# A change to a kernel

A Trainium2 kernel in Tile for eight cores. Each change is traced through the code before it is run; then its result is given, and at the end why.

## The inputs

From the reference program:

~~~python
kernel_name = 'mk_flamingo_gated_d1_seqx_r4_a90fb8'
~~~

The reference program's inputs, by name, type and shape, before any split over the cores:

~~~text
x: bfloat16 [2, 1024, 256]
ctx_1024: bfloat16 [2, 77, 256]
g_xattn: bfloat16 [1]
g_ffn: bfloat16 [1]
L0_xattn_Wq: bfloat16 [256, 256]
L0_xattn_bq: bfloat16 [256]
L0_xattn_Wk: bfloat16 [256, 256]
L0_xattn_bk: bfloat16 [256]
L0_xattn_Wv: bfloat16 [256, 256]
L0_xattn_bv: bfloat16 [256]
L0_xattn_Wo: bfloat16 [256, 256]
L0_xattn_bo: bfloat16 [256]
L0_ffn_Wg: bfloat16 [256, 8]
L0_ffn_W1: bfloat16 [8, 256, 512]
L0_ffn_W2: bfloat16 [8, 256, 512]
L0_ffn_W3: bfloat16 [8, 512, 256]
~~~

## The kernel

This version passes the check below.

~~~python
import concourse.bass as bass
from concourse import mybir
from concourse.libnrt import PhysicalAddress, get_dma_mask_from_physical, logical_to_physical_core_id
from concourse.kernels.custom_comms.operand import DstId, remote_transfer
F32, F16, BF = mybir.dt.float32, mybir.dt.float16, mybir.dt.bfloat16
ACT = mybir.ActivationFunctionType
ALU = mybir.AluOpType
AX = mybir.AxisListType
def input_shard_spec():
    return {
        "x": ("core_a", ("core_b", "hbm"), None),
        "ctx_1024": ("core_a", None, None),
    }
def phys(lg, parity):
    return logical_to_physical_core_id(lg, parity, trn_type="TRN2")
def kernel(tc, ins, outs):
    nc = tc.nc
    out = outs[0]
    x, ctx = ins["x"], ins["ctx_1024"]
    S = 77
    I = lambda n: ins["L0_" + n]
    mm = nc.tensor.matmul
    TK = [slice(0, 128), slice(128, 256)]
    SP = 80
    with (
        tc.sbuf_pool(name="sb", bufs=1) as sb,
        tc.sbuf_pool(name="wk", bufs=2) as wk,
        tc.psum_pool(name="ps", bufs=6) as psp,
        tc.psum_pool(name="pa", bufs=1) as psa,
        tc.manual_schedule(engines={mybir.EngineType.PE, mybir.EngineType.Activation, mybir.EngineType.DVE, mybir.EngineType.Pool}),
    ):
        def dummies(n):
            for _ in range(n):
                mm(warm[:, 0:128], lhsT=wz[:], rhs=wz[:], start=True, stop=True)
        def bank(dt=F32, n=512):
            return psp.tile([128, n], dt, tag="b", name="b")
        x_sb = sb.tile([128, 2, 256], BF, name="x_sb")
        ctx_sb = sb.tile([S, 256], BF, name="ctx_sb")
        Wk = sb.tile([128, 2, 256], BF, name="Wk_")
        Wv = sb.tile([128, 2, 256], BF, name="Wv_")
        Wq = sb.tile([128, 2, 256], BF, name="Wq_")
        Wo = sb.tile([128, 2, 256], BF, name="Wo_")
        Wg = sb.tile([128, 2, 8], BF, name="Wg_")
        bqk = sb.tile([4, 128], BF, name="bqk")
        bvo = sb.tile([128, 2, 256], BF, name="bvo")
        gts = sb.tile([128, 2], BF, name="gts")
        W1 = sb.tile([128, 8, 2, 512], BF, name="W1_")
        W2 = sb.tile([128, 8, 2, 512], BF, name="W2_")
        W3 = sb.tile([128, 8, 4, 256], BF, name="W3_")
        kc = lambda w: w.rearrange("(c p) n -> p c n", p=128)
        nc.sync.dma_start(out=x_sb[:], in_=x[0].rearrange("(t p) d -> p t d", t=2))
        nc.scalar.dma_start(out=ctx_sb[:], in_=ctx[0])
        nc.sync.dma_start(out=Wk[:], in_=kc(I("xattn_Wk")[:, :]))
        nc.scalar.dma_start(out=bqk[2:4, :], in_=I("xattn_bk")[:].rearrange("(c p) -> c p", p=128))
        nc.sync.dma_start(out=Wq[:], in_=kc(I("xattn_Wq")[:, :]))
        nc.scalar.dma_start(out=bqk[0:2, :], in_=I("xattn_bq")[:].rearrange("(c p) -> c p", p=128))
        nc.scalar.preload_act_table_set("natural_log_exp_and_others")
        nc.sync.dma_start(out=Wv[:], in_=kc(I("xattn_Wv")[:, :]))
        idh = sb.tile([128, 128], F16, name="idh")
        tri = sb.tile([128, 128], F16, name="tri")
        ones = sb.tile([128, 128], F16, name="ones")
        hm8 = sb.tile([128, 8], F16, name="hm8")
        hm = sb.tile([128, 8, SP], F16, name="hm")
        wz = sb.tile([128, 128], F16, name="wz")
        ioti = sb.tile([128, 256], mybir.dt.int32, name="ioti")
        iotr = sb.tile([128, 256], F16, name="iotr")
        iotpi = sb.tile([128, 2], mybir.dt.int32, name="iotpi")
        iotp = sb.tile([128, 2], F32, name="iotp")
        epsc = sb.tile([128, 1], F32, name="epsc")
        Va = sb.tile([S, 16, 17], F16, name="Va")
        nc.vector.memset(wz[:], 0.0)
        nc.vector.memset(ones[:], 1.0)
        nc.vector.memset(hm8[:], 0.25)
        nc.vector.memset(epsc[:], 1e-5)
        nc.vector.memset(Va[:], 1.0)
        nc.gpsimd.affine_select(out=idh[:], in_=ones[:], compare_op=ALU.is_equal, fill=0.0, base=0,
                                pattern=[[-1, 128]], channel_multiplier=1)
        nc.gpsimd.affine_select(out=hm8[:], in_=hm8[:], compare_op=ALU.is_ge, fill=0.0, base=0,
                                pattern=[[-16, 8]], channel_multiplier=1)
        nc.gpsimd.affine_select(out=hm8[:], in_=hm8[:], compare_op=ALU.is_ge, fill=0.0, base=15,
                                pattern=[[16, 8]], channel_multiplier=-1)
        nc.vector.tensor_copy(hm[:], hm8[:].unsqueeze(2).to_broadcast([128, 8, SP]))
        nc.gpsimd.dma_start(out=bvo[:, 0, :], in_=I("xattn_bv")[:].partition_broadcast(128))
        nc.gpsimd.dma_start(out=bvo[:, 1, :], in_=I("xattn_bo")[:].partition_broadcast(128))
        nc.gpsimd.dma_start(out=gts[:, 0:1], in_=ins["g_xattn"][:].partition_broadcast(128))
        nc.gpsimd.dma_start(out=gts[:, 1:2], in_=ins["g_ffn"][:].partition_broadcast(128))
        nc.gpsimd.affine_select(out=tri[:], in_=ones[:], compare_op=ALU.is_ge, fill=0.0, base=0,
                                pattern=[[1, 128]], channel_multiplier=-1)
        nc.gpsimd.iota(ioti[:], pattern=[[1, 256]], base=1, channel_multiplier=0)
        nc.gpsimd.iota(iotpi[:], pattern=[[128, 2]], base=1, channel_multiplier=1)
        nc.gpsimd.tensor_copy(iotr[:], ioti[:])
        nc.gpsimd.tensor_copy(iotp[:], iotpi[:])
        nc.sync.dma_start(out=Wo[:], in_=kc(I("xattn_Wo")[:, :]))
        nc.sync.dma_start(out=Wg[:], in_=kc(I("ffn_Wg")[:, :]))
        for e in range(8):
            nc.sync.dma_start(out=W1[:, e], in_=kc(I("ffn_W1")[e]))
            nc.sync.dma_start(out=W2[:, e], in_=kc(I("ffn_W2")[e]))
            nc.sync.dma_start(out=W3[:, e], in_=kc(I("ffn_W3")[e]))
        warm = psa.tile([128, 512], F32, name="warm")
        dummies(17)
        st = sb.tile([128, 4, 6], F32, name="st")
        mv = sb.tile([128, 4, 2], F32, name="mv")
        rs = sb.tile([128, 4], F32, name="rs")
        def stats(i, src):
            nc.vector.bn_stats(st[:, i, :], src)
            nc.vector.bn_aggr(mv[:, i, :], st[:, i, :])
        def rstd(i):
            nc.scalar.activation(rs[:, i:i + 1], mv[:, i, 1:2], ACT.Ln, bias=epsc[:])
            nc.scalar.activation(rs[:, i:i + 1], rs[:, i:i + 1], ACT.Exp, scale=-0.5)
        def norm(i, src, dst):
            nc.vector.tensor_scalar(dst, src, mv[:, i, 0:1], rs[:, i:i + 1], ALU.subtract, ALU.mult)
        xn = sb.tile([128, 2, 256], F16, name="xn")
        xnT = sb.tile([128, 2, 2, 128], F16, name="xnT")
        qT = sb.tile([128, 2, 2, 128], F16, name="qT")
        cT = sb.tile([128, 2, S], F16, name="cT")
        bqkT = sb.tile([128, 4], F32, name="bqkT")
        kt = sb.tile([128, 2, SP], F16, name="kt")
        Kbd = sb.tile([128, 2, 8, SP], F16, name="Kbd")
        nm_ = sb.tile([128, 2, 16], BF, name="nm_")
        x1 = sb.tile([128, 2, 256], F16, name="x1")
        x1T = sb.tile([128, 2, 2, 128], F16, name="x1T")
        PT = sb.tile([S, 2, 16, 128], F16, name="PT")
        tg = sb.tile([128, 2], F32, name="tg")
        yn = sb.tile([128, 2, 256], F16, name="yn")
        w = sb.tile([128, 2, 8], F16, name="w")
        def xT(t):
            p = bank()
            for c in range(2):
                mm(p[:, c * 128:(c + 1) * 128], lhsT=xn[:, t, c * 128:(c + 1) * 128], rhs=idh[:], start=True, stop=True)
            nc.scalar.activation(xnT[:, t].rearrange("p c n -> p (c n)"), p[:, 0:256], ACT.Identity)
        def Q(t):
            p = bank()
            for m in range(2):
                for c in range(2):
                    mm(p[:, m * 128:(m + 1) * 128], lhsT=Wq[:, c, m * 128:(m + 1) * 128], rhs=xnT[:, t, c, :], start=c == 0, stop=c == 1)
            nc.scalar.activation(qT[:, t, 0, :], p[:, 0:128], ACT.Identity, bias=bqkT[:, 0:1])
            nc.vector.tensor_scalar(qT[:, t, 1, :], p[:, 128:256], bqkT[:, 1:2], None, ALU.add)
        def smax(t, g):
            p = bank()
            m, h0 = g // 2, (g % 2) * 4
            mm(p[:, 0:4 * S].rearrange("p (h k) -> p h k", k=S), lhsT=qT[:, t, m, :], rhs=Kbd[:, m, h0:h0 + 4, 0:S], start=True, stop=True)
            nc.vector.tensor_reduce(
                nm_[:, t, 4 * g:4 * g + 4], p[:, 0:4 * S].rearrange("p (h k) -> p h k", k=S), AX.X, ALU.max, negate=True)
        def probs(t, g):
            p = bank()
            m, h0 = g // 2, (g % 2) * 4
            for j in range(4):
                h = 4 * g + j
                sl = slice(j * 128, (j + 1) * 128)
                mm(p[:S, sl], lhsT=Kbd[:, m, h0 + j, 0:S], rhs=qT[:, t, m, :], start=True, stop=False)
                mm(p[:S, sl], lhsT=nm_[:, t, h:h + 1].to_broadcast([128, S]), rhs=idh[:], start=False, stop=True)
            nc.scalar.activation(PT[:, t, 4 * g:4 * g + 4, :].rearrange("p h k -> p (h k)"), p[:S, :], ACT.Exp)
        def av_mm(t, g, av):
            for j in range(4):
                h = 4 * g + j
                mm(av[:, h * 17:(h + 1) * 17], lhsT=PT[:, t, h, :], rhs=Va[:, h, :], start=True, stop=True)
        def o_part(t, av):
            av3 = av[:, 0:272].rearrange("p (h d) -> p h d", d=17)
            rc = wk.tile([128, 16], F32, name="rc")
            nc.vector.reciprocal(rc[:], av3[:, :, 16])
            o = wk.tile([128, 256], F16, name="o")
            nc.vector.tensor_tensor(out=o[:].rearrange("p (h d) -> p h d", d=16), in0=av3[:, :, 0:16],
                                    in1=rc[:].unsqueeze(2).to_broadcast([128, 16, 16]), op=ALU.mult)
            return o
        def evac(eng, dst, src):
            if eng == "a":
                nc.scalar.activation(dst, src, ACT.Identity)
            else:
                nc.vector.tensor_copy(dst, src)
        def wo_part(t, o, eng):
            pt = bank()
            for c in range(2):
                mm(pt[:, c * 128:(c + 1) * 128], lhsT=o[:, c * 128:(c + 1) * 128], rhs=idh[:], start=True, stop=True)
            oT = wk.tile([128, 256], F16, name="oT")
            evac(eng, oT[:], pt[:, 0:256])
            return oT
        def x1_part(t, oT):
            po = bank()
            mm(po[:, 0:256], lhsT=idh[:], rhs=bvo[:, 1, :], start=True, stop=False)
            for c in range(2):
                mm(po[:, 0:256], lhsT=oT[:, c * 128:(c + 1) * 128], rhs=Wo[:, c, :], start=False, stop=c == 1)
            nc.vector.scalar_tensor_tensor(out=x1[:, t, :], in0=po[:, 0:256], scalar=tg[:, 0:1], in1=x_sb[:, t, :],
                                           op0=ALU.mult, op1=ALU.add)
        stats(0, x_sb[:, 0, :])
        p = bank()
        for c in range(2):
            mm(p[:, c * S:(c + 1) * S], lhsT=ctx_sb[:, c * 128:(c + 1) * 128], rhs=idh[:S, :S], start=True, stop=True)
        nc.vector.tensor_copy(cT[:].rearrange("p c n -> p (c n)"), p[:, 0:2 * S])
        rstd(0)
        stats(1, x_sb[:, 1, :])
        rstd(1)
        dummies(3)
        norm(0, x_sb[:, 0, :], xn[:, 0, :])
        pk = bank()
        for m in range(2):
            for c in range(2):
                mm(pk[:, m * S:(m + 1) * S], lhsT=Wk[:, c, m * 128:(m + 1) * 128], rhs=cT[:, c, :], start=c == 0, stop=c == 1)
        pb = bank()
        mm(pb[:, 0:4], lhsT=bqk[:], rhs=idh[:4, :4], start=True, stop=True)
        nc.vector.tensor_copy(bqkT[:], pb[:, 0:4])
        for m in range(2):
            nc.vector.tensor_scalar(kt[:, m, 0:S], pk[:, m * S:(m + 1) * S], bqkT[:, 2 + m:3 + m], None, ALU.add)
        norm(1, x_sb[:, 1, :], xn[:, 1, :])
        for m in range(2):
            nc.vector.tensor_tensor(
                out=Kbd[:, m, :, 0:S],
                in0=kt[:, m, 0:S].unsqueeze(1).to_broadcast([128, 8, S]),
                in1=hm[:, :, 0:S], op=ALU.mult)
        xT(0)
        dummies(4)
        Q(0)
        xT(1)
        dummies(4)
        smax(0, 0)
        smax(0, 1)
        Q(1)
        smax(0, 2)
        smax(0, 3)
        pv_ = bank()
        for c in range(2):
            mm(pv_[:S, 0:256], lhsT=cT[:, c, :], rhs=Wv[:, c, :], start=c == 0, stop=False)
        mm(pv_[:S, 0:256], lhsT=idh[:S, :S], rhs=bvo[:S, 0, :], start=False, stop=True)
        nc.scalar.activation(Va[:, :, 0:16], pv_[:S, 0:256].rearrange("p (h d) -> p h d", d=16), ACT.Identity)
        pcs = bank()
        for c in range(2):
            mm(pcs[:, 0:8], lhsT=ones[:], rhs=Wg[:, c, :], start=c == 0, stop=c == 1)
        ncs = sb.tile([128, 8], F32, name="ncs")
        nc.scalar.activation(ncs[:], pcs[:, 0:8], ACT.Identity, scale=-1.0)
        for g in range(4):
            probs(0, g)
            smax(1, g)
        nc.vector.tensor_scalar(tg[:], gts[:], 30.0, None, ALU.min)
        nc.scalar.activation(tg[:], tg[:], ACT.Exp, scale=2.0)
        nc.vector.tensor_scalar(tg[:], tg[:], 1.0, None, ALU.add)
        nc.vector.reciprocal(tg[:], tg[:])
        nc.vector.tensor_scalar(tg[:], tg[:], -2.0, 1.0, ALU.mult, ALU.add)
        av0 = bank()
        for g in range(4):
            av_mm(0, g, av0)
            probs(1, g)
        o0 = o_part(0, av0)
        oT0 = wo_part(0, o0, "v")
        x1_part(0, oT0)
        av1 = bank()
        for g in range(4):
            av_mm(1, g, av1)
        o1 = o_part(1, av1)
        lgt = sb.tile([128, 2, 8], F32, name="lgt")
        top = sb.tile([128, 2, 8], F32, name="top")
        M = sb.tile([128, 2, 8], F16, name="M")
        R1 = sb.tile([128, 2, 8], F32, name="R1")
        R1h = sb.tile([128, 2, 8], F16, name="R1h")
        nv = sb.tile([128, 2], F32, name="nv")
        ex = sb.tile([128, 2, 8], F32, name="ex")
        sm = sb.tile([128, 2], F32, name="sm")
        def yT(t):
            p = bank()
            for c in range(2):
                mm(p[:, c * 128:(c + 1) * 128], lhsT=x1[:, t, c * 128:(c + 1) * 128], rhs=idh[:], start=True, stop=True)
            nc.scalar.activation(x1T[:, t].rearrange("p c n -> p (c n)"), p[:, 0:256], ACT.Identity)
        def logits(t):
            p = bank()
            for c in range(2):
                mm(p[:, 0:8], lhsT=x1T[:, t, c, :], rhs=Wg[:, c, :], start=c == 0, stop=c == 1)
            nc.vector.scalar_tensor_tensor(out=lgt[:, t, :], in0=ncs[:], scalar=mv[:, 2 + t, 0:1], in1=p[:, 0:8],
                                           op0=ALU.mult, op1=ALU.add)
            nc.vector.max(top[:, t, :], lgt[:, t, :])
            nc.vector.tensor_scalar(M[:, t, :], lgt[:, t, :], top[:, t, 1:2], None, ALU.is_ge)
        def gate_exp(t):
            nc.vector.scalar_tensor_tensor(out=nv[:, t:t + 1], in0=top[:, t, 0:1], scalar=-1.0, in1=rs[:, 2 + t:3 + t],
                                           op0=ALU.mult, op1=ALU.mult)
            nc.scalar.activation(ex[:, t, :], lgt[:, t, :], ACT.Exp, bias=nv[:, t:t + 1], scale=rs[:, 2 + t:3 + t])
        def gate_w(t):
            nc.vector.scalar_tensor_tensor(out=ex[:, t, :], in0=lgt[:, t, :], scalar=top[:, t, 1:2], in1=ex[:, t, :],
                                           op0=ALU.is_ge, op1=ALU.mult, accum_out=sm[:, t:t + 1])
            nc.vector.reciprocal(sm[:, t:t + 1], sm[:, t:t + 1])
            nc.vector.tensor_scalar(w[:, t, :], ex[:, t, :], sm[:, t:t + 1], None, ALU.mult)
        def rank(t):
            p = bank()
            mm(p[:, 0:8], lhsT=tri[:], rhs=M[:, t, :], start=True, stop=t == 0)
            if t == 1:
                mm(p[:, 0:8], lhsT=ones[:], rhs=M[:, 0, :], start=False, stop=True)
                for s in range(2):
                    mm(p[:, 8:16], lhsT=ones[:], rhs=M[:, s, :], start=s == 0, stop=s == 1)
            nc.vector.tensor_tensor(out=R1[:, t, :], in0=p[:, 0:8], in1=M[:, t, :], op=ALU.mult)
            return p
        oT1 = wo_part(1, o1, "a")
        yT(0)
        stats(2, x1[:, 0, :])
        x1_part(1, oT1)
        rstd(2)
        yT(1)
        norm(2, x1[:, 0, :], yn[:, 0, :])
        logits(0)
        rank(0)
        stats(3, x1[:, 1, :])
        gate_exp(0)
        rstd(3)
        logits(1)
        prk = rank(1)
        cnt = sb.tile([128, 1], F32, name="cnt")
        cnti = sb.tile([128, 1], mybir.dt.int32, name="cnti")
        acc = psa.tile([128, 512], F32, name="acc")
        def perm(e, ps):
            t_ = wk.tile([128, 2, 128], F16, name="perm", bufs=4)
            for t in range(2):
                nc.vector.tensor_scalar(t_[:, t, :], iotr[:, ps * 128:(ps + 1) * 128], R1[:, t, e:e + 1], None, ALU.is_equal)
            return t_
        def gather(P):
            p = bank()
            for c in range(2):
                for t in range(2):
                    mm(p[:, c * 128:(c + 1) * 128], lhsT=yn[:, t, c * 128:(c + 1) * 128], rhs=P[:, t, :], start=t == 0, stop=t == 1)
            return p
        def gevac(p):
            g = wk.tile([128, 2, 128], F16, name="xg")
            nc.scalar.activation(g[:].rearrange("p c n -> p (c n)"), p[:, 0:256], ACT.Identity)
            return g
        def up(W, e, g):
            p = bank()
            for j in range(4):
                for c in range(2):
                    mm(p[:, j * 128:(j + 1) * 128], lhsT=W[:, e, c, j * 128:(j + 1) * 128], rhs=g[:, c, :], start=c == 0, stop=c == 1)
            return p
        def moe(ps, before_first):
            perms, xgs, hs, ys, pts = {}, {}, {}, {}, {}
            perms[0] = perm(0, ps)
            before_first()
            xgs[0] = gevac(gather(perms[0]))
            perms[1] = perm(1, ps)
            for e in range(8 + 2):
                if e < 8:
                    if e + 2 < 8:
                        perms[e + 2] = perm(e + 2, ps)
                    pu = up(W1, e, xgs[e])
                    su = wk.tile([128, 512], BF, name="su")
                    nc.scalar.activation(su[:], pu[:], ACT.Silu)
                    if e + 1 < 8:
                        xgs[e + 1] = gevac(gather(perms[e + 1]))
                    pv = up(W2, e, xgs[e])
                    prb = bank()
                    for t in range(2):
                        mm(prb[:, TK[t]], lhsT=R1h[:, t, e:e + 1].to_broadcast([128, 128]), rhs=idh[:], start=True, stop=True)
                    h = hs[e] = wk.tile([128, 512], BF, name="hT")
                    nc.vector.tensor_tensor(out=h[:], in0=su[:], in1=pv[:], op=ALU.mult)
                    pt = pts[e] = wk.tile([128, 256], BF, name="pt", bufs=3)
                    nc.vector.tensor_scalar(pt[:], prb[:, 0:256], iotp[:, ps:ps + 1], None, ALU.is_equal)
                if 1 <= e < 9:
                    f = e - 1
                    py = bank()
                    for t in range(2):
                        mm(py[:, 256:257], lhsT=perms[f][:, t, :], rhs=w[:, t, f:f + 1], start=t == 0, stop=t == 1)
                    for j in range(4):
                        mm(py[:, 0:256], lhsT=hs[f][:, j * 128:(j + 1) * 128], rhs=W3[:, f, j, :], start=j == 0, stop=j == 3)
                    ws = wk.tile([128, 1], F32, name="ws")
                    nc.vector.tensor_copy(ws[:], py[:, 256:257])
                    y = ys[f] = wk.tile([128, 256], BF, name="y")
                    nc.scalar.activation(y[:], py[:, 0:256], ACT.Identity, scale=ws[:])
                if e >= 2:
                    f = e - 2
                    for t in range(2):
                        mm(acc[:, t * 256:(t + 1) * 256], lhsT=pts[f][:, TK[t]], rhs=ys[f][:],
                           start=(ps == 0 and f == 0 and t == 0), stop=f == 7, skip_group_check=True)
        def finish_routing():
            norm(3, x1[:, 1, :], yn[:, 1, :])
            nc.vector.tensor_copy(R1h[:], R1[:])
            gate_exp(1)
            gate_w(0)
            gate_w(1)
            nc.vector.tensor_reduce(cnt[:], prk[:, 8:16], AX.X, ALU.max)
            nc.vector.tensor_copy(cnti[:], cnt[:])
        moe(0, finish_routing)
        if 0:
            moe(1, lambda: None)
        mine = sb.tile([128, 2, 256], BF, name="mine")
        every = [sb.tile([128, 8, 256], BF, name=f"every{t}") for t in range(2)]
        flat = out.rearrange("b s d -> (b s) d").rearrange("(r t p) d -> t p r d", r=8, t=2)
        with tc.collective(replica_groups=[list(range(8))], shared_outs=[e[:] for e in every], sems=2) as cc:
            for t in range(2):
                nc.vector.scalar_tensor_tensor(out=mine[:, t, :], in0=acc[:, t * 256:(t + 1) * 256], scalar=tg[:, 1:2],
                                               in1=x1[:, t, :], op0=ALU.mult, op1=ALU.add)
            for arm in tc.SwitchCoreId([mybir.EngineType.Pool, mybir.EngineType.SP, mybir.EngineType.Activation], n=512):
                rank = arm.logical % 8
                lead = arm.logical - rank
                me, dst = arm.pa.phys, phys(lead, arm.node_id_4)
                if rank != 0:
                    pa = PhysicalAddress.from_phys(dst)
                    for t in range(2):
                        cc.remote_dma_fused([remote_transfer(
                            dst_ids=[DstId(rid=pa.rid, pnc=pa.pnc)],
                            dma_engine_mask=get_dma_mask_from_physical(me, dst),
                            remote_sem=cc.sems[t].sem,
                            src=mine[:, t, :],
                            dst=every[t][:, rank, :])])
                else:
                    cc.wait_entry_barrier(synchronizes=[])
                    for t in range(2):
                        tot = sum(bin(get_dma_mask_from_physical(phys(lead + r, arm.node_id_4), me)).count("1")
                                  for r in range(1, 8))
                        cc.wait_inc(cc.sems[t], tot, acquire=[every[t][:]])
                    for t in range(2):
                        nc.scalar.dma_start(out=flat[t, :, 0, :], in_=mine[:, t, :])
                    for t in range(2):
                        nc.sync.dma_start(out=flat[t, :, 1:8, :], in_=every[t][:, 1:8, :])
~~~

## The check

Each version is built for the chip and then run in the instruction-level simulator with its race detector on. The run must end, and the outputs must be finite and agree with the reference within bounds. A version can fail by a data race, a semaphore race, a deadlock, NaN or inf, wrong values, a read of memory that it has not written, or a refusal by the build. The simulator fills memory that was never written with NaN and refuses most reads of bytes that still belong to an earlier tile. Tile gives a tile its slot at its first write; tiles of one tag take their slots in the order in which the code first writes them, while other ready work may be reordered; a deadlock over slots is found when the kernel is built.

## Change 1, to the kernel above

~~~diff
--- before.py
+++ after.py
@@ -1,5 +1,5 @@
 import concourse.bass as bass
-from concourse import mybir
+from concourse import dve_ops, mybir
 from concourse.libnrt import PhysicalAddress, get_dma_mask_from_physical, logical_to_physical_core_id
 from concourse.kernels.custom_comms.operand import DstId, remote_transfer
 F32, F16, BF = mybir.dt.float32, mybir.dt.float16, mybir.dt.bfloat16
@@ -22,13 +22,17 @@
     mm = nc.tensor.matmul
     TK = [slice(0, 128), slice(128, 256)]
     SP = 80
+    ENG = {mybir.EngineType.PE, mybir.EngineType.Activation, mybir.EngineType.DVE, mybir.EngineType.Pool}
     with (
         tc.sbuf_pool(name="sb", bufs=1) as sb,
         tc.sbuf_pool(name="wk", bufs=2) as wk,
-        tc.psum_pool(name="ps", bufs=6) as psp,
         tc.psum_pool(name="pa", bufs=1) as psa,
-        tc.manual_schedule(engines={mybir.EngineType.PE, mybir.EngineType.Activation, mybir.EngineType.DVE, mybir.EngineType.Pool}),
     ):
+      acc = psa.tile([128, 512], F32, name="acc")
+      with (
+        tc.psum_pool(name="ps", bufs=7) as psp,
+        tc.manual_schedule(engines=ENG),
+      ):
         def dummies(n):
             for _ in range(n):
                 mm(warm[:, 0:128], lhsT=wz[:], rhs=wz[:], start=True, stop=True)
@@ -64,8 +68,8 @@
         wz = sb.tile([128, 128], F16, name="wz")
         ioti = sb.tile([128, 256], mybir.dt.int32, name="ioti")
         iotr = sb.tile([128, 256], F16, name="iotr")
-        iotpi = sb.tile([128, 2], mybir.dt.int32, name="iotpi")
-        iotp = sb.tile([128, 2], F32, name="iotp")
+        iotpi = sb.tile([128, 4], mybir.dt.int32, name="iotpi")
+        iotp = sb.tile([128, 4], F32, name="iotp")
         epsc = sb.tile([128, 1], F32, name="epsc")
         Va = sb.tile([S, 16, 17], F16, name="Va")
         nc.vector.memset(wz[:], 0.0)
@@ -87,7 +91,7 @@
         nc.gpsimd.affine_select(out=tri[:], in_=ones[:], compare_op=ALU.is_ge, fill=0.0, base=0,
                                 pattern=[[1, 128]], channel_multiplier=-1)
         nc.gpsimd.iota(ioti[:], pattern=[[1, 256]], base=1, channel_multiplier=0)
-        nc.gpsimd.iota(iotpi[:], pattern=[[128, 2]], base=1, channel_multiplier=1)
+        nc.gpsimd.iota(iotpi[:], pattern=[[128, 4]], base=1, channel_multiplier=1)
         nc.gpsimd.tensor_copy(iotr[:], ioti[:])
         nc.gpsimd.tensor_copy(iotp[:], iotpi[:])
         nc.sync.dma_start(out=Wo[:], in_=kc(I("xattn_Wo")[:, :]))
@@ -96,7 +100,7 @@
             nc.sync.dma_start(out=W1[:, e], in_=kc(I("ffn_W1")[e]))
             nc.sync.dma_start(out=W2[:, e], in_=kc(I("ffn_W2")[e]))
             nc.sync.dma_start(out=W3[:, e], in_=kc(I("ffn_W3")[e]))
-        warm = psa.tile([128, 512], F32, name="warm")
+        warm = acc
         dummies(17)
         st = sb.tile([128, 4, 6], F32, name="st")
         mv = sb.tile([128, 4, 2], F32, name="mv")
@@ -249,7 +253,8 @@
         top = sb.tile([128, 2, 8], F32, name="top")
         M = sb.tile([128, 2, 8], F16, name="M")
         R1 = sb.tile([128, 2, 8], F32, name="R1")
-        R1h = sb.tile([128, 2, 8], F16, name="R1h")
+        zero8 = sb.tile([128, 8], F32, name="zero8")
+        nc.gpsimd.memset(zero8[:], 0.0)
         nv = sb.tile([128, 2], F32, name="nv")
         ex = sb.tile([128, 2, 8], F32, name="ex")
         sm = sb.tile([128, 2], F32, name="sm")
@@ -298,80 +303,154 @@
         rstd(3)
         logits(1)
         prk = rank(1)
-        cnt = sb.tile([128, 1], F32, name="cnt")
-        cnti = sb.tile([128, 1], mybir.dt.int32, name="cnti")
-        acc = psa.tile([128, 512], F32, name="acc")
-        def perm(e, ps):
-            t_ = wk.tile([128, 2, 128], F16, name="perm", bufs=4)
+        PE, AC, DV = mybir.EngineType.PE, mybir.EngineType.Activation, mybir.EngineType.DVE
+        cnti = sb.tile([1, 8], mybir.dt.int32, name="cnti")
+        basei = sb.tile([1, 8], mybir.dt.int32, name="basei")
+        cum = sb.tile([128, 8], F32, name="cum")
+        G = sb.tile([128, 2, 8], F32, name="G")
+        GA = sb.tile([128, 2, 2], F16, name="GA")
+        gm = sb.tile([128, 2, 2], F32, name="gm")
+        wA = sb.tile([128, 2, 2], F32, name="wA")
+        wAh = sb.tile([128, 2, 2], F16, name="wAh")
+        gsb = sb.tile([128, 2, 256], F16, name="gsb")
+        wsb = sb.tile([128, 2, 256], F16, name="wsb")
+        ypk = sb.tile([128, 2, 768], BF, name="ypk")
+        ysb = sb.tile([128, 4, 256], BF, name="ysb")
+        nc.vector.tensor_scalar(cnti[:], prk[0:1, 8:16], 1.0, None, ALU.max)
+        _, n_e = nc.values_load_multi_w_load_instructions(
+            cnti[0:1, 0:8], engines=[PE, AC, DV], min_val=1, max_val=256,
+            skip_runtime_bounds_check_because="a sum of a 0/1 mask over 256 tokens, at least 1")
+        def perm(e, eng):
+            t_ = wk.tile([128, 2, 256], F16, name="perm", bufs=3)
             for t in range(2):
-                nc.vector.tensor_scalar(t_[:, t, :], iotr[:, ps * 128:(ps + 1) * 128], R1[:, t, e:e + 1], None, ALU.is_equal)
+                eng.tensor_scalar(t_[:, t, :], iotr[:], R1[:, t, e:e + 1], None, ALU.is_equal)
             return t_
-        def gather(P):
-            p = bank()
+        perms = {0: perm(0, nc.vector)}
+        norm(3, x1[:, 1, :], yn[:, 1, :])
+        perms[1] = perm(1, nc.gpsimd)
+        gate_exp(1)
+        def slots():
+            nc.vector.tensor_copy(cum[:], prk[:, 8:16])
+            nc.vector.tensor_tensor_scan(G[:, 0, :], cum[:], zero8[:], 0.0, ALU.add, ALU.add)
+            nc.vector.tensor_tensor(out=cum[:], in0=G[:, 0, :], in1=cum[:], op=ALU.subtract)
+            nc.vector.tensor_scalar(basei[:], cum[0:1, :], 512.0, None, ALU.min)
+            gate_w(0)
+            gate_w(1)
+            for t in range(2):
+                nc.vector.tensor_tensor(out=G[:, t, :], in0=M[:, t, :], in1=cum[:], op=ALU.mult)
+            nc.vector.tensor_tensor(out=G[:], in0=G[:], in1=R1[:], op=ALU.add)
+            nc.vector.tensor_reduce(gm[:, :, 0], G[:], AX.X, ALU.max)
+            nc.vector.tensor_reduce(gm[:, :, 1], G[:], AX.X, ALU.add)
+            nc.vector.tensor_tensor(out=gm[:, :, 1], in0=gm[:, :, 1], in1=gm[:, :, 0], op=ALU.subtract)
+            nc.vector.tensor_copy(GA[:], gm[:])
+            for t in range(2):
+                nc.vector.scalar_tensor_tensor(out=G[:, t, :], in0=G[:, t, :], scalar=gm[:, t, 0:1], in1=w[:, t, :],
+                                               op0=ALU.is_equal, op1=ALU.mult, accum_out=wA[:, t, 0:1])
+            nc.vector.tensor_scalar(wA[:, :, 1], wA[:, :, 0], -1.0, 1.0, ALU.mult, ALU.add)
+            nc.vector.tensor_copy(wAh[:], wA[:])
+      with (
+        tc.sbuf_pool(name="mk", bufs=2) as mk,
+        tc.psum_pool(name="pm", bufs=1) as pm,
+        tc.manual_schedule(engines=ENG),
+      ):
+        slots()
+        py2 = [pm.tile([128, 2, 256], F32, name=f"py{i}") for i in range(2)]
+        for i in range(2):
+            nc.vector.memset(py2[i][:], 0.0)
+        _, base = nc.values_load_multi_w_load_instructions(
+            basei[0:1, 0:8], engines=[AC], min_val=0, max_val=512,
+            skip_runtime_bounds_check_because="clamped to 512")
+        kr = {}
+        for eng, vals in ((nc.tensor, (1,)), (nc.scalar, (1, 4, 256, 260)), (nc.vector, (1, 2, 4, 256, 260))):
+            kr[eng] = {v: eng.to_reg(v) for v in vals}
+        def pat(eng, n, step, num):
+            k = kr[eng]
+            return [(k[1], n), (k[step] if step else 0, k[num]), (0, k[1]), (0, k[1])]
+        def shapes(e):
+            q = 3 * (e % 3)
+            rp = nc.tensor.shape_register(q)
+            nc.tensor.move_shape([rp], [pat(nc.tensor, n_e[e], 0, 1)])
+            ra = [nc.scalar.shape_register(q + i) for i in range(2)]
+            nc.scalar.move_shape(ra, [pat(nc.scalar, n_e[e], 256, 4), pat(nc.scalar, n_e[e], 260, 4)])
+            rd = [nc.vector.shape_register(q + i) for i in range(3)]
+            nc.vector.move_shape(rd, [pat(nc.vector, n_e[e], 256, 4), pat(nc.vector, n_e[e], 260, 4), pat(nc.vector, n_e[e], 256, 2)])
+            return rp, ra, rd
+        def gather(e):
+            p = pm.tile([128, 2, 256], F32, tag="xg", name="pxg")
+            rp, _, rd = R[e]
             for c in range(2):
                 for t in range(2):
-                    mm(p[:, c * 128:(c + 1) * 128], lhsT=yn[:, t, c * 128:(c + 1) * 128], rhs=P[:, t, :], start=t == 0, stop=t == 1)
-            return p
-        def gevac(p):
-            g = wk.tile([128, 2, 128], F16, name="xg")
-            nc.scalar.activation(g[:].rearrange("p c n -> p (c n)"), p[:, 0:256], ACT.Identity)
+                    mm(p[:, c, :].shape_from_register(rp), lhsT=yn[:, t, c * 128:(c + 1) * 128],
+                       rhs=perms[e][:, t, :].shape_from_register(rp), start=t == 0, stop=t == 1)
+            g = mk.tile([128, 2, 256], F16, name="xg")
+            nc.vector.tensor_copy(g[:].shape_from_register(rd[2]), p[:].shape_from_register(rd[2]))
             return g
-        def up(W, e, g):
-            p = bank()
+        def up(W, e, g, tag):
+            p = pm.tile([128, 4, 256], F32, tag=tag, name="p" + tag)
+            rp = R[e][0]
             for j in range(4):
                 for c in range(2):
-                    mm(p[:, j * 128:(j + 1) * 128], lhsT=W[:, e, c, j * 128:(j + 1) * 128], rhs=g[:, c, :], start=c == 0, stop=c == 1)
+                    mm(p[:, j, :].shape_from_register(rp), lhsT=W[:, e, c, j * 128:(j + 1) * 128],
+                       rhs=g[:, c, :].shape_from_register(rp), start=c == 0, stop=c == 1)
             return p
-        def moe(ps, before_first):
-            perms, xgs, hs, ys, pts = {}, {}, {}, {}, {}
-            perms[0] = perm(0, ps)
-            before_first()
-            xgs[0] = gevac(gather(perms[0]))
-            perms[1] = perm(1, ps)
-            for e in range(8 + 2):
-                if e < 8:
-                    if e + 2 < 8:
-                        perms[e + 2] = perm(e + 2, ps)
-                    pu = up(W1, e, xgs[e])
-                    su = wk.tile([128, 512], BF, name="su")
-                    nc.scalar.activation(su[:], pu[:], ACT.Silu)
-                    if e + 1 < 8:
-                        xgs[e + 1] = gevac(gather(perms[e + 1]))
-                    pv = up(W2, e, xgs[e])
-                    prb = bank()
-                    for t in range(2):
-                        mm(prb[:, TK[t]], lhsT=R1h[:, t, e:e + 1].to_broadcast([128, 128]), rhs=idh[:], start=True, stop=True)
-                    h = hs[e] = wk.tile([128, 512], BF, name="hT")
-                    nc.vector.tensor_tensor(out=h[:], in0=su[:], in1=pv[:], op=ALU.mult)
-                    pt = pts[e] = wk.tile([128, 256], BF, name="pt", bufs=3)
-                    nc.vector.tensor_scalar(pt[:], prb[:, 0:256], iotp[:, ps:ps + 1], None, ALU.is_equal)
-                if 1 <= e < 9:
-                    f = e - 1
-                    py = bank()
-                    for t in range(2):
-                        mm(py[:, 256:257], lhsT=perms[f][:, t, :], rhs=w[:, t, f:f + 1], start=t == 0, stop=t == 1)
+        def bcast(src, dst):
+            for k in range(2):
+                for t in range(2):
+                    mm(acc[:, k * 256 + t * 128:k * 256 + (t + 1) * 128], lhsT=src[:, t, k:k + 1].to_broadcast([128, 128]),
+                       rhs=idh[:], start=True, stop=True)
+            nc.scalar.activation(dst[:].rearrange("p k n -> p (k n)"), acc[:], ACT.Identity)
+        ohs = {}
+        def onehot(b):
+            ab = []
+            for k in range(2):
+                o_ = mk.tile([128, 256], F16, name=f"oh{k}")
+                nc.vector.scalar_tensor_tensor(out=o_[:], in0=gsb[:, k, :], scalar=iotp[:, b:b + 1], in1=wsb[:, k, :],
+                                               op0=ALU.is_equal, op1=ALU.mult)
+                ab.append(o_)
+            oh = ohs[b] = mk.tile([128, 256], F16, name="oh", bufs=4)
+            nc.gpsimd.tensor_tensor(out=oh[:], in0=ab[0][:], in1=ab[1][:], op=ALU.add)
+        R, xgs, hs = {}, {}, {}
+        R[0] = shapes(0)
+        xgs[0] = gather(0)
+        for e in range(9):
+            if e < 8:
+                rp, ra, rd = R[e]
+                if e + 2 < 8:
+                    perms[e + 2] = perm(e + 2, nc.gpsimd)
+                pu = up(W1, e, xgs[e], "u")
+                su = mk.tile([128, 4, 260], BF, name="su")
+                nc.scalar.activation(su[:, :, 0:256].shape_from_register(ra[1]), pu[:].shape_from_register(ra[0]), ACT.Silu)
+                pv = up(W2, e, xgs[e], "v")
+                if e + 1 < 8:
+                    R[e + 1] = shapes(e + 1)
+                    xgs[e + 1] = gather(e + 1)
+                h = hs[e] = mk.tile([128, 4, 256], BF, name="hT")
+                nc.vector.custom_op(dve_ops.TENSOR_TENSOR_REDUCE, out=h[:].shape_from_register(rd[0]),
+                                    in0=pv[:].shape_from_register(rd[0]), in1=su[:, :, 0:256].shape_from_register(rd[1]), s1=1.0)
+            if e >= 1:
+                f = e - 1
+                py = py2[f % 2]
+                rf = R[f][0]
+                for c in range(2):
                     for j in range(4):
-                        mm(py[:, 0:256], lhsT=hs[f][:, j * 128:(j + 1) * 128], rhs=W3[:, f, j, :], start=j == 0, stop=j == 3)
-                    ws = wk.tile([128, 1], F32, name="ws")
-                    nc.vector.tensor_copy(ws[:], py[:, 256:257])
-                    y = ys[f] = wk.tile([128, 256], BF, name="y")
-                    nc.scalar.activation(y[:], py[:, 0:256], ACT.Identity, scale=ws[:])
-                if e >= 2:
-                    f = e - 2
-                    for t in range(2):
-                        mm(acc[:, t * 256:(t + 1) * 256], lhsT=pts[f][:, TK[t]], rhs=ys[f][:],
-                           start=(ps == 0 and f == 0 and t == 0), stop=f == 7, skip_group_check=True)
-        def finish_routing():
-            norm(3, x1[:, 1, :], yn[:, 1, :])
-            nc.vector.tensor_copy(R1h[:], R1[:])
-            gate_exp(1)
-            gate_w(0)
-            gate_w(1)
-            nc.vector.tensor_reduce(cnt[:], prk[:, 8:16], AX.X, ALU.max)
-            nc.vector.tensor_copy(cnti[:], cnt[:])
-        moe(0, finish_routing)
-        if 0:
-            moe(1, lambda: None)
+                        mm(py[:, c, :].shape_from_register(rf), lhsT=W3[:, f, j, c * 128:(c + 1) * 128],
+                           rhs=hs[f][:, j, :].shape_from_register(rf), start=j == 0, stop=j == 3)
+                nc.scalar.activation(ypk[:, :, bass.ds(base[f], 256)], py[:], ACT.Identity)
+            if e == 0:
+                bcast(GA, gsb)
+            if e == 1:
+                bcast(wAh, wsb)
+            if 3 <= e < 7:
+                onehot(e - 3)
+        pt = pm.tile([128, 4, 256], F32, tag="u", name="pt")
+        for b in range(4):
+            for c in range(2):
+                mm(pt[:, b, c * 128:(c + 1) * 128], lhsT=ypk[:, c, b * 128:(b + 1) * 128], rhs=idh[:], start=True, stop=True)
+            evac("av"[b % 2], ysb[:, b, :], pt[:, b, :])
+        for b in range(4):
+            for t in range(2):
+                mm(acc[:, t * 256:(t + 1) * 256], lhsT=ohs[b][:, TK[t]], rhs=ysb[:, b, :],
+                   start=b == 0 and t == 0, stop=b == 3, skip_group_check=True)
         mine = sb.tile([128, 2, 256], BF, name="mine")
         every = [sb.tile([128, 8, 256], BF, name=f"every{t}") for t in range(2)]
         flat = out.rearrange("b s d -> (b s) d").rearrange("(r t p) d -> t p r d", r=8, t=2)
~~~

### Trace

1. The diff, in order.
- Import: adds `dve_ops`.
- Pools: `acc` is taken from `psa` first, `ps` becomes 7 buffers in an inner `with`, and `ENG` names the manually scheduled engines.
- `iotpi`/`iotp`: widened from 2 to 4 columns, with the iota pattern `[[128, 4]]`.
- `warm = acc`: the dummy matmuls share `acc`'s bank.
- `R1h` goes; `zero8` arrives, memset on Pool.
- Routing: `cnti` becomes [1,8]. New tiles are `basei`, `cum`, `G`, `GA`, `gm`, `wA`, `wAh`, `gsb`, `wsb`, `ypk`, `ysb`. Counts are loaded into registers on PE, ACT and DVE.
- `perm` becomes 256 wide with 3 buffers, partly on Pool. `slots()` is defined in the first block and called in the second.
- Second block: pools `mk` and `pm`, shape registers, the expert loop, and a transpose and scatter into `acc`. The output code stays.

2. PSUM space. First block: `acc` takes 1 bank and `ps` 7, so 8. Second block: py0 and py1 are 2×256×4 = 2048 B each, one bank apiece. `xg` takes one bank. `u` and `v` are 4×256×4 = 4096 B, two banks each. That is 2+1+2+2 = 7, plus `acc`, so 8 of 8. It fits only because `ps` is closed before `pm` opens. Each `p[:, j, :]` is 1 KiB and starts on a 1 KiB multiple, so no matmul output crosses a bank.

3. `warm = acc`. The dummies write `acc[:, 0:128]` with start and stop, on PE alone. Later `bcast` writes columns 0–127, 128–255, 256–383 and 384–511, so `nc.scalar.activation(dst..., acc[:], ...)` reads only written columns. The last use has `start=b == 0 and t == 0`. As the Trainium skill's PSUM page states, that start clears the written-bits of the whole bank, so t=1 at b=0 overwrites and b=1..3 add. The old bcast values do not leak into the sum.

4. Counts. `prk[0:1, 8:16]` holds the sum of M over both token tiles. `max` with 1 gives 1..256, and the float result goes to int32 `cnti`. The registers are requested on `[PE, AC, DV]`, exactly the engines that call `move_shape` with `n_e`. `base` is requested on AC alone, and its only user is the ACT write to `ypk`. Its range is 0..512, and 512+256 = 768 is the width of `ypk`. In bounds.

5. `slots()` arithmetic. The scan gives inclusive counts (cum + 0 + previous); subtracting the counts gives the exclusive base. With counts 60, 70, 50, … the bases are 0, 60, 130, …. `R1` is a 1-based rank, so `G = M*cum + R1` is a 1-based slot, at most 512. `gm[...,0]` is the larger slot, and sum minus max is the other. F16 holds integers to 2048, so `GA` is exact. `wA[...,0]` picks the weight whose slot equals the max, and the other is 1 minus it, since `gate_w` normalises two weights. `iotp[:, b]` is p+1+128b, matching 1-based slots, while `ypk` column `base+n` is the 0-based slot. Both sides agree.

6. Does `slots()` read a tile whose pool has closed? `nc.vector.tensor_copy(cum[:], prk[:, 8:16])` executes in the second block, while `prk` came from `psp`. Inside `ps`, no `bank()` call follows `rank(1)`, so its slot is not recycled there. In `pm`, the first writes are the `memset(py2[i][:], 0.0)` lines, traced after `slots()` and on the same engine, DVE. The first PE write to `pm` is `gather(0)`, traced later still. Tile generates each tile's release to depend on all of its accessors, and a slot is given at first write, so the release of `prk` can include this read and nothing earlier in program order asks for its bank. The printed lines do not show whether a tile may be touched after its pool's `with` ends; a refusal there stays possible.

7. Stale columns in py. e=1 handles f=0: the matmul writes `n_e[0]` columns of py0, the rest being zero from the memset. ACT then copies all 512 columns. f=2 reuses py0, whose tail holds f=0's finite results. Do stale tails reach `ypk`? Expert f writes 256 columns from `base[f]`, and f+1 starts at base[f]+n_f and overwrites the tail. For f=7, base+n is 512 and the tail falls at or beyond column 512, which the `b` loop (0..511) never reads. Steps never exceed 256, so 0..511 has no hole. A zero count runs one column and is overwritten by the next expert, or lies at 512. Closed by `bass.ds(base[f], 256)` being written in f order on one engine.

8. Shape patterns. `pat(nc.vector, n, 256, 2)` walks 2 rows of `p` and `g`. 256/4 fits `pu`, `pv` and `h`, and 260/4 fits `su`, whose rows are 260 wide. The `kr` keys cover every lookup: tensor needs 1; scalar 1, 4, 256, 260; vector also 2. Each consumer reads just the `n_e` columns its producer wrote, so the NaN fill is not met.

9. Shape register reuse. Register sets start at 0, 3 and 6. In trip e the live sets are e-1 (W3), e, and e+1. Trip e=2 writes set 0 for expert 3; expert 0's last use was W3 in trip 1, earlier on the same engine. For ACT and DVE the last uses are earlier still. Closed.

10. Slots, and a cycle? `perm` has 3 slots. Trip 1 writes perms[3] over perms[0], whose reader `gather(0)` precedes it. `xg` in PSUM has one slot: gather(e+1) follows the copy of e. `u` of e+1 waits for Silu(e), and `v` of e+1 for the custom op of e. PE runs u(e), v(e), gather(e+1), W3(e-1). DVE runs copy(e+1), then op(e). ACT runs Silu(e), then `ypk`(e-1). Every wait points backward in trace order. `hT` has two slots, for e and e-1. `oh` has 4, one per b, all live to the end. At the tail `pt` reuses `u` after Silu(7).

11. Engine legality. Pool receives `perm` (iotr, R1: SBUF), `zero8`, and the one-hot add in SBUF; none touches PSUM. The custom op has one PSUM input, `pv`, with `su` in SBUF, so the one-PSUM-input rule of the Trainium skill's PSUM page holds. DVE's and ACT's PSUM accesses are F32. The behaviour of `TENSOR_TENSOR_REDUCE` with `s1=1.0` and no accumulator is not printed; `out` receives in0 and in1 as a gated product would, and nothing shown contradicts that.

12. Bank sharing at the end. `pt` blocks 0 and 1 share a bank, and ACT evacuates block 0 while DVE evacuates block 1 and PE writes block 1. Tile serialises same-bank accesses of two engines within a tensor, so these are ordered. `onehot` runs at e=3..6, after `bcast` at e=0 and e=1, so `gsb` and `wsb` are written first.

13. Orientation. W3 as lhsT with h as rhs gives [d, slot]. The `pt` matmul against `idh` turns that into [slot, d]. `ohs[b][:, TK[t]]` as lhsT contracts slots and yields [token, d], matching `mine`. Rounding the weights and slots' outputs to F16 and BF is no coarser than before.

14. Weighing. No wrong value, unwritten read or cycle was found. The riskiest access is the late read of `prk`; it closes on `slots()` standing before the `py2` memsets, with the release depending on all accessors. What remains is an unseen builder rule on closed pools, the custom op, or register counts. The forecast is a pass, with moderate confidence.

Verdict before the run: it passes the check (chance of passing: 66 in 100).

### Result

The version was refused by the build.

~~~text
AssertionError: this matmul with shape_from_register operands is refused. Verified on hardware, with 128 partitions in rhs and in out at tile_position (0, 0): bf16 without a perf_mode; fp8 DoubleRow / DoubleRowSwInterleave without is_transpose. Got perf_mode=None, rhs dtype float16, 128 partitions in rhs and 128 in out at (0, 0), is_transpose=false on TRN2
~~~

## Trying a fix

The message refuses a matmul whose operands use shape_from_register because its rhs dtype is float16; without a perf_mode the verified form is bf16. The 128 partitions, tile position (0, 0) and is_transpose=false already fit. The first such matmul is in gather(0): its rhs is perms[e][:, t, :], and change 1 keeps the perm tile F16 while adding the register shape. The same slip stands in up, whose rhs is g, the F16 tile xg. The W3 matmul has BF on both sides. A repair that keeps `shape_from_register` on these matmuls without a perf_mode must supply BF for perm and xg. Perm holds only 0 and 1, exact in bf16. The message names only the rhs, but yn, the gather's F16 lhsT, should be BF too: gather is its only reader, and xg then copies its values exactly, so the activation is rounded once.

~~~diff
--- before.py
+++ after.py
@@ -126,5 +126,5 @@
         PT = sb.tile([S, 2, 16, 128], F16, name="PT")
         tg = sb.tile([128, 2], F32, name="tg")
-        yn = sb.tile([128, 2, 256], F16, name="yn")
+        yn = sb.tile([128, 2, 256], BF, name="yn")
         w = sb.tile([128, 2, 8], F16, name="w")
         def xT(t):
@@ -322,5 +322,5 @@
             skip_runtime_bounds_check_because="a sum of a 0/1 mask over 256 tokens, at least 1")
         def perm(e, eng):
-            t_ = wk.tile([128, 2, 256], F16, name="perm", bufs=3)
+            t_ = wk.tile([128, 2, 256], BF, name="perm", bufs=3)
             for t in range(2):
                 eng.tensor_scalar(t_[:, t, :], iotr[:], R1[:, t, e:e + 1], None, ALU.is_equal)
@@ -383,5 +383,5 @@
                     mm(p[:, c, :].shape_from_register(rp), lhsT=yn[:, t, c * 128:(c + 1) * 128],
                        rhs=perms[e][:, t, :].shape_from_register(rp), start=t == 0, stop=t == 1)
-            g = mk.tile([128, 2, 256], F16, name="xg")
+            g = mk.tile([128, 2, 256], BF, name="xg")
             nc.vector.tensor_copy(g[:].shape_from_register(rd[2]), p[:].shape_from_register(rd[2]))
             return g
~~~

All three register-shaped matmul sites then have BF operands on both sides, with 128 partitions. BF and F16 both take two bytes, so no space total changes. Routing reads x1T, not yn, so the chosen experts stay; the expert input is coarser, yet the gated product was already BF. The new risk is that rounding against the bounds. Hidden faults may follow in the custom op, the register shapes or the base-offset write, none of which the build reached. Chance of passing: 66 in 100.

The patched version passed the check.

The run confirms that the message's fault is gone and the BF rounding stays within the bounds; the patched version was not run on a chip. The patch cures the fault for the check and gives up F16 precision in the expert input. The forecast's "none of which the build reached" is false for the register shapes: `R[0] = shapes(0)` precedes `xgs[0] = gather(0)`.

## Why change 1 failed

The rule that decides the case is the builder's, known from its message: with a register shape, a matmul is accepted only in the verified forms, and dtype is part of each form. Before change 1 the same F16 rhs tiles were read through static slices, so that rule did not apply to them.

On a chip. The build refuses this version, so no program exists and nothing reaches a chip.

The trace in hindsight. Step 8 covered "Shape patterns" and tested strides, counts and `kr` keys, then closed without asking which operands a register shape is allowed on. Step 11, "Engine legality", listed Pool operands, PSUM inputs and the custom op, and visited no matmul. A legal dtype for an ordinary matmul was assumed to stay legal with `shape_from_register`.

The code showed the contrast beforehand: among the three newly register-shaped rhs operands, `perm` and `xg` were `F16` while `hT` was `BF`. The exact list of verified forms came only with the message.

Step 14 listed the remaining risks as a builder rule on closed pools, the custom op and register counts; the dtype of those operands was missing, and the forecast of a pass was wrong. Step 6's worry about reading `prk` after its pool ends did not come true: the patched version keeps that read and passes. Step 8's "Each consumer reads just the `n_e` columns its producer wrote" is too wide: the ACT copy of `py[:]` into `ypk` reads all 512 columns, and it is the `memset` of `py2`, named in step 7, that makes every one of them a written column.

To carry over. When a change puts `shape_from_register` on matmul operands, check every such matmul against the verified forms in the message: the rhs dtype and perf_mode (bf16 without a perf_mode, or the listed fp8 modes without is_transpose), and 128 partitions in rhs and out at tile position (0, 0). What a statically shaped matmul took is no guide.
